# A change to a kernel

A Trainium2 kernel in raw Bass. Each change is traced through the code before it is run; then its result is given, and at the end why.

## The inputs

From the reference program:

~~~python
kernel_name = 'mk_xattn_ffn_d4_seqx_r8_f6d955'
~~~

The reference program's inputs, by name, type and shape:

~~~text
x: float32 [4, 512, 128]
ctx_1024: float32 [4, 32, 128]
mask_Bx1xS2_if1: int32 [4, 1, 32]
mask_BxSxS2_if1: int32 [4, 512, 32]
L0_xattn_Wq: float32 [128, 128]
L0_xattn_Wk: float32 [128, 128]
L0_xattn_Wv: float32 [128, 128]
L0_xattn_Wo: float32 [128, 128]
L0_ffn_gate_w: float32 [128, 8]
L0_ffn_fc_w: float32 [8, 128, 512]
L0_ffn_proj_w: float32 [8, 512, 128]
L1_xattn_Wq: float32 [128, 128]
L1_xattn_bq: float32 [128]
L1_xattn_Wk: float32 [128, 128]
L1_xattn_bk: float32 [128]
L1_xattn_Wv: float32 [128, 128]
L1_xattn_bv: float32 [128]
L1_ffn_Wr: float32 [128, 8]
L1_ffn_br: float32 [8]
L1_ffn_W1: float32 [8, 128, 256]
L1_ffn_b1: float32 [8, 256]
L1_ffn_W2: float32 [8, 256, 128]
L1_ffn_b2: float32 [8, 128]
L2_xattn_Wq: float32 [128, 1024]
L2_xattn_Wkv: float32 [128, 2048]
L2_xattn_Wout: float32 [1024, 128]
L2_xattn_bout: float32 [128]
L2_ffn_w1: float32 [512, 128]
L2_ffn_conv_w: float32 [512, 1, 3]
L2_ffn_conv_b: float32 [512]
L2_ffn_w2: float32 [128, 512]
L3_xattn_Wq: float32 [128, 128]
L3_xattn_bq: float32 [128]
L3_xattn_Wk: float32 [128, 128]
L3_xattn_bk: float32 [128]
L3_xattn_Wv: float32 [128, 128]
L3_xattn_bv: float32 [128]
L3_xattn_Wo: float32 [128, 128]
L3_xattn_bo: float32 [128]
L3_ffn_w_gate: float32 [128, 8]
L3_ffn_w_gate_up: float32 [8, 128, 1024]
L3_ffn_w_down: float32 [8, 512, 128]
~~~

## The kernel

This version passes the check below. Parts that the changes do not touch are left out, as marked.

~~~python
from contextlib import ExitStack
import concourse.bass as bass
from concourse import mybir
F32 = mybir.dt.float32
F32R = mybir.dt.float32r
BF16 = mybir.dt.bfloat16
I32 = mybir.dt.int32
ACT = mybir.ActivationFunctionType
ALU = mybir.AluOpType
AX = mybir.AxisListType
P = 128
B, S, D = 4, 512, 128
# ... lines 13 to 16 left out
TILES = B * S // P
BT = S // P
GROUPS = 2
GT = TILES // GROUPS
GB = B // GROUPS
E, TOPK = 8, 2
# ... lines 23 to 25 left out
NT = (GT * P * TOPK + E * (P - 1)) // P
# ... lines 27 to 55 left out
def build(nc, p0, p1, p3, cols, rows, bias, x, mask0, mask3, fc0, pj0, fc1, pj1, fc3, pj3,
          wkv, wq2, wout2, w1t, w2t, cw, out):
    ctx = ExitStack()
    with ctx:
        def sb(name, shape, dt):
            return ctx.enter_context(nc.sbuf_tensor(name, shape, dt))
        def sem(name):
            return ctx.enter_context(nc.semaphore(name))
# ... lines 64 to 69 left out
        bank = [ctx.enter_context(nc.psum_tensor(f"bank{i}", [P, 512], F32)) for i in range(8)]
# ... lines 71 to 73 left out
        ones_bf = sb("ones_bf", [P, P], BF16)
# ... lines 75 to 138 left out
        gates = sb("gates", [P, TOPK, TILES], F32)
# ... lines 140 to 143 left out
        slot_f = sb("slot_f", [P, TOPK, GT], F32)
        slot_i = sb("slot_i", [P, TOPK, TILES], I32)
# ... lines 146 to 222 left out
        in_w0, in_mask0 = (
            sem(n) for n in ("in_w0", "in_mask0"))
        in_x = [sem(f"in_x{g}") for g in range(GROUPS)]
        in_raw = [sem(f"in_raw{i}") for i in range(RAW)]
        zeroed, const_ready, pool_chain, dve_chain = (
            sem(n) for n in ("zeroed", "const_ready", "pool_chain", "dve_chain"))
        zeros_ready, xn_ready = (
            sem(n) for n in ("zeros_ready", "xn_ready"))
        setup_mm, setup_evac, m_evac, ctx4_ready, mrow_ready = (
            sem(n) for n in ("setup_mm", "setup_evac", "m_evac", "ctx4_ready", "mrow_ready"))
        xt_mm, xt_ready = (
            sem(n) for n in ("xt_mm", "xt_ready"))
        s_mm, s_sub, s_exp, pt_mm, pt_ready = (
            sem(n) for n in ("s_mm", "s_sub", "s_exp", "pt_mm", "pt_ready"))
        o_mm, o_norm, ot_mm, ot_ready, wo_mm, x_added = (
            sem(n) for n in ("o_mm", "o_norm", "ot_mm", "ot_ready", "wo_mm", "x_added"))
        lg_mm, both_ready, rank_mm, routed, dl_ready, ex_ready = (
            sem(n) for n in ("lg_mm", "both_ready", "rank_mm", "routed", "dl_ready", "ex_ready"))
        scattered = [sem(f"scattered{g}") for g in range(GROUPS)]
        y_stored = [sem(f"y_stored{i}") for i in range(RING)]
        gathered = [[sem(f"gathered{g}{k}") for k in range(TOPK)] for g in range(GROUPS)]
        x_loaded = [sem(f"x_loaded{i}") for i in range(RING)]
        w_split = sem("w_split")
        ex_t, ex_xh, ex_xl, ex_up, ex_act = (
            sem(n) for n in ("ex_t", "ex_xh", "ex_xl", "ex_up", "ex_act"))
        ex_ht, ex_hh, ex_hl, ex_dn, ex_y = (
            sem(n) for n in ("ex_ht", "ex_hh", "ex_hl", "ex_dn", "ex_y"))
        stored = sem("stored")
        in_w1, in_w3, in_col, in_row, in_bias, in_rows, in_mask3, in_l2, in_ff2 = (
            sem(n) for n in ("in_w1", "in_w3", "in_col", "in_row", "in_bias", "in_rows", "in_mask3", "in_l2", "in_ff2"))
        s1_mm, s1_evac, s2_mm, s2_evac, s2_act, r_mm, r_evac = (
            sem(n) for n in ("s1_mm", "s1_evac", "s2_mm", "s2_evac", "s2_act", "r_mm", "r_evac"))
        a1_s, a1_sub, a1_exp, a1_p, a1_pt, a1_ptc, a1_o, a1_added = (
            sem(n) for n in ("a1_s", "a1_sub", "a1_exp", "a1_p", "a1_pt", "a1_ptc", "a1_o", "a1_added"))
        x2_n, x2_t, x2_xl, x2_q, x2_m, x2_e, x2_o, x2_ot, x2_otc, x2_y, x2_yc, x2_mm, x2_added = (
            sem(n) for n in ("x2_n", "x2_t", "x2_xl", "x2_q", "x2_m", "x2_e", "x2_o", "x2_ot", "x2_otc", "x2_y", "x2_yc",
                             "x2_mm", "x2_added"))
        fs_sum, fs_mm, fs_ready = (sem(n) for n in ("fs_sum", "fs_mm", "fs_ready"))
        f2_xq, f2_xt, f2_xh, f2_xl, f2_h, f2_z, f2_zq, f2_qt, f2_qtc, f2_dn, f2_added = (
            sem(n) for n in ("f2_xq", "f2_xt", "f2_xh", "f2_xl", "f2_h", "f2_z", "f2_zq", "f2_qt", "f2_qtc",
                             "f2_dn", "f2_added"))
        ex_mul = sem("ex_mul")
        experts_known = sem("experts_known")
        bias_split, bias_out, rows_out, in_key_rows, sel_ready, fs_read, fs_taps = (
            sem(n) for n in ("bias_split", "bias_out", "rows_out", "in_key_rows", "sel_ready", "fs_read", "fs_taps"))
        combined = sem("combined")
        N_W1, N_W3 = 2 * E, 4 * E
        N_D3, N_U3 = N_W3 + E, N_W3 + 2 * E
        mask3_i = XNR[0:PARTS + K, :, :].rearrange("p t d -> p (t d)").bitcast(I32)
        bias1 = bias_rows[:, 0:E * 256].rearrange("i (e f) -> i e f", e=E)
        bias2 = bias_rows[:, E * 256:].rearrange("i (e f) -> i e f", e=E)
        bias_flat = bias_dram.rearrange("i p c -> i (p c)")
        oT = wkv_s[:, INNER:2 * INNER].rearrange("p (c r) -> p c r", c=IC)
        kq = wkv_s[:, 0:INNER]
        zq = w1_s[:, :].bitcast(BF16).rearrange("p (i f) -> p i f", i=2)
        def y_banks_of(layer):
            return [bank[7]] if layer["up"] > layer["f"] else [bank[7], bank[3]]
        block = ctx.enter_context(nc.Block())
        @block.sync
        def _(sp):
            x_v = x.rearrange("(g t p) d -> g p t d", g=GROUPS, p=P)
            sp.dma_start(X[:, 0:GT, :], x_v[0]).then_inc(in_x[0], 16)
            sp.dma_start(w0[:, :], p0).then_inc(in_w0, 16)
            sp.dma_start(mask0_i[:, :, :], mask0).then_inc(in_mask0, 16)
            sp.dma_start(X[:, GT:TILES, :], x_v[1]).then_inc(in_x[1], 16)
            sp.dma_start(bias_s[:, :], bias).then_inc(in_bias, 16)
            sp.dma_start(col[:, :], cols).then_inc(in_col, 16)
            sp.dma_start(row[:, :], rows).then_inc(in_row, 16)
            sp.dma_start(w1[:, :], p1).then_inc(in_w1, 16)
            sp.dma_start(w3[:, :], p3).then_inc(in_w3, 16)
            def load_weights(n0, matrices):
                for i, (src, width) in enumerate(matrices):
                    n = n0 + i
                    if n >= RAW:
                        sp.wait_ge(w_split, n - RAW + 1)
                    dst = raw[:, n % RAW, 0:width]
                    if src.shape[0] != P:
                        src = src.rearrange("(c p) d -> p c d", p=P)
                        dst = dst.rearrange("p (c d) -> p c d", d=D)
                    sp.dma_start(dst, src).then_inc(in_raw[n % RAW], 16)
            sp.wait_ge(zeros_ready, 1)
            for g in range(GROUPS):
                sp.dma_start(xs_tiles[g].rearrange("t p d -> p t d"),
                             zeros[:, :].unsqueeze(1).broadcast_to([P, NT, D])).then_inc(zeroed, 16)
            load_weights(0, [(w[e], 512) for e in range(E) for w in (fc0, pj0)])
            def experts(layer):
                base = layer * SLOTS
                def load(g, t, s):
                    sp.dma_start(xrow[s][:, :],
                                 xs_tiles[g][bass.ds(t - g * NT, 1)].rearrange("a p d -> p (a d)")).then_inc(x_loaded[s], 16)
                def store(g, t, s):
                    sp.wait_ge(ex_y, t + base + 1)
# ... lines 315 to 322 left out
                sp.wait_ge(scattered[0], 16 * TOPK * GT * (layer + 1))
                if layer:
# ... lines 325 to 330 left out
                while t < SLOTS:
                    ends = [e for e in (NT, NT + LAG, SLOTS) if e > t]
                    rounds = (ends[0] - t) // RING if t % RING == 0 else 0
                    if t == NT:
                        sp.wait_ge(scattered[1], 16 * TOPK * GT * (layer + 1))
# ... lines 336 to 380 left out
        def _(pool):
# ... lines 382 to 387 left out
            pool.sem_inc(zeros_ready, 1)
# ... lines 389 to 392 left out
            pool.memset(ones_bf[:, :], 1.0)
# ... lines 394 to 398 left out
            link(pool.affine_select(out=head_mask[:, :], in_=head_mask[:, :], compare_op=ALU.is_ge, fill=0.0,
                                    base=0, pattern=[[-DK, H]], channel_multiplier=1))
            link(pool.affine_select(out=head_mask[:, :], in_=head_mask[:, :], compare_op=ALU.is_ge, fill=0.0,
                                    base=DK - 1, pattern=[[DK, H]], channel_multiplier=-1))
            link(pool.affine_select(out=chunk_mask[:, :], in_=chunk_mask[:, :], compare_op=ALU.is_ge, fill=0.0,
                                    base=0, pattern=[[-K, HPC]], channel_multiplier=1))
            link(pool.affine_select(out=chunk_mask[:, :], in_=chunk_mask[:, :], compare_op=ALU.is_ge, fill=0.0,
                                    base=K - 1, pattern=[[K, HPC]], channel_multiplier=-1))
            link(pool.affine_select(out=before_bf[:, :], in_=ones_bf[:, :], compare_op=ALU.is_ge, fill=0.0,
                                    base=-1, pattern=[[1, P]], channel_multiplier=-1))
            bm = batch_mask[:, :].rearrange("p (b k) -> p b k", b=B)
            link(pool.affine_select(out=bm, in_=bm, compare_op=ALU.is_ge, fill=0.0,
                                    base=0, pattern=[[-K, B], [0, K]], channel_multiplier=1))
            link(pool.affine_select(out=bm, in_=bm, compare_op=ALU.is_ge, fill=0.0,
                                    base=K - 1, pattern=[[K, B], [0, K]], channel_multiplier=-1))
            link(pool.affine_select(out=late[:, :], in_=late[:, :], compare_op=ALU.is_ge, fill=0.0,
                                    base=-K, pattern=[[0, 1]], channel_multiplier=1))
            pool.iota(expert_i[:, :], [[-1, E]], base=E, channel_multiplier=0)
            pool.iota(tile_i[:, :, :], [[1, NT], [0, E]], base=0, channel_multiplier=0).then_inc(const_ready, 1)
            pool.wait_ge(const_ready, 1)
            pool.tensor_copy(prefer[:, :], expert_i[:, :])
            pool.tensor_copy(tile_no[:, :, :], tile_i[:, :, :])
            pool.tensor_copy(ident_bf[:, :], ident[:, :])
            for scan in (inc_a[:, :], inc_b[:, :], ahead_a[:, :, :, :], ahead_b[:, :, :, :]):
                ins = pool.memset(scan, 0.0)
            link(ins)
            pool.sem_inc(const_ready, 1)
            def split(n0, matrices):
                for i, dst in enumerate(matrices):
                    n = n0 + i
                    src = raw[:, n % RAW, 0:dst.shape[2]]
                    pool.wait_ge(in_raw[n % RAW], 16 * (n // RAW + 1))
                    link(pool.tensor_copy(dst[:, 0, :], src))
                    pool.tensor_tensor(dst[:, 1, :], src, dst[:, 0, :].bitcast(F32),
                                       ALU.subtract).then_inc(w_split, 1)
            def scatter(r):
                g = r % GROUPS
                if r == 0:
                    pool.wait_ge(zeroed, 16 * GROUPS)
                pool.wait_ge(routed, r + 1)
                for k in range(TOPK):
                    for j in range(GT):
                        t = g * GT + j
                        pool.indirect_dma_start(
                            out=xs_dram[g], out_offset=bass.IndirectOffsetOnAxis(ap=slot_i[:, k, t:t + 1], axis=0),
                            in_=XNR[:, t, :], in_offset=None).then_inc(scattered[g], 16)
            def gather(m):
                g = m % GROUPS
                for i in range(RING):
                    pool.wait_ge(y_stored[i], 16 * (m // GROUPS * uses(SLOTS, i) + uses((g + 1) * NT, i)))
                for k, dst in enumerate((XNR[:, g * GT:(g + 1) * GT, :], YG[g][:, :, :])):
                    for j in range(GT):
                        t = g * GT + j
                        pool.indirect_dma_start(
                            out=dst[:, j, :], out_offset=None, in_=ys_dram[g],
                            in_offset=bass.IndirectOffsetOnAxis(ap=slot_i[:, k, t:t + 1], axis=0)).then_inc(gathered[g][k], 16)
            split(0, [w[:, e, :, :] for e in range(E) for w in (WA, WB)])
            w1_halves = [WC[:, e, :, c:c + 256] for e in range(E) for c in (0, 256)]
            split(N_W1, w1_halves[:-RAW])
            scatter(0)
            scatter(1)
            split(N_W3 - RAW, w1_halves[-RAW:])
            link(pool.memset(score_rows[:, :, :], 0.0))
            pool.affine_select(out=score_rows[:, :, :].rearrange("p b (h k) -> p (b h) k", h=H),
                               in_=score_rows[:, :, :].rearrange("p b (h k) -> p (b h) k", h=H),
                               compare_op=ALU.not_equal, fill=1.0, base=-PARTS, pattern=[[0, B * H], [-1, K]],
                               channel_multiplier=1).then_inc(sel_ready, 1)
            gather(0)
            gather(1)
            scatter(2)
            scatter(3)
            gather(2)
            gather(3)
            pool.wait_ge(ex_dn, 2 * SLOTS)
            split(N_W3, [WC[:, e, :, :] for e in range(E)])
            pool.wait_ge(x2_added, 1)
            split(N_D3, [WB[:, e, :, :] for e in range(E)])
            pool.wait_ge(f2_added, TILES)
            split(N_U3, [WA[:, e, :, :] for e in range(E)])
            scatter(4)
            scatter(5)
            gather(4)
            gather(5)
        @block.scalar
        def _(act):
            def evac_xt(n, batches=range(B)):
                for q in batches:
                    act.wait_ge(xt_mm, turn_of(n, q) + 1)
                    act.activation(XT[:, q * BT:(q + 1) * BT, :], bank[4 + q][:, :].rearrange("p (t c) -> p t c", c=P),
                                   ACT.Copy).then_inc(xt_ready, 1)
            def setup(i):
# ... lines 490 to 510 left out
            def experts(layer):
                L = MOE[layer]
                f = L["f"]
                nc_f = f // P
                base = layer * SLOTS
# ... lines 516 to 625 left out
        def _(dve):
# ... lines 627 to 666 left out
            def mask_row():
                dve.wait_ge(in_mask0, 16)
                dve.tensor_scalar(mrow, mask0_i[:, :, :].unsqueeze(2).broadcast_to([1, B, H, K]),
# ... lines 670 to 678 left out
            def keys(i):
# ... lines 680 to 683 left out
                else:
# ... lines 685 to 687 left out
                    dve.tensor_copy(bq_cols[:, :, :].rearrange("p a b -> p (a b)")[:, 0::B + 1], bq3.broadcast_to([P, B]))
                    link(dve.tensor_scalar(kT[:, :, :], kps, bk3, None, ALU.add))
                for b in range(B):
                    dve.tensor_tensor(kbd[:, b, :, :], kT[:, b, :].unsqueeze(1).broadcast_to([P, H, K]),
                                      head_mask[:, :].unsqueeze(2).broadcast_to([P, H, K]), ALU.mult).then_inc(setup_evac, 1)
# ... lines 693 to 696 left out
            def values(i):
                dve.wait_ge(setup_mm, (i + 1) * (B + 2))
                for b in range(B):
                    v = bank[3][:, b * P:(b + 1) * P].rearrange("p (c h d) -> p c h d", c=HC, h=HPC)
                    dve.tensor_tensor(VB[:, b, :, 0:HPC * DK].rearrange("p c (h d) -> p c h d", h=HPC), v,
                                      chunk_mask[:, :].unsqueeze(1).unsqueeze(3).broadcast_to([P, HC, HPC, DK]), ALU.mult)
                    ins = dve.tensor_copy(VB[:, b, :, HPC * DK:VW], chunk_mask[:, :].unsqueeze(1).broadcast_to([P, HC, HPC]))
                ins.then_inc(setup_evac, 1)
            def attention(a):
                for s in range(TILES + 6):
                    if s < TILES:
# ... lines 708 to 710 left out
                        dve.tensor_tensor(PR[:, s % 2, :].rearrange("p (h k) -> p h k", h=H), sc,
                                          smax[:, s % 2, :].unsqueeze(2).broadcast_to([P, H, K]),
# ... lines 713 to 723 left out
                    if 0 <= j < TILES:
# ... lines 725 to 727 left out
                        dve.tensor_tensor(ON[:, j % 2, :].rearrange("p (c h d) -> p c h d", c=HC, h=HPC),
                                          o[:, :, 0:HPC * DK].rearrange("p c (h d) -> p c h d", h=HPC),
                                          rsum[:, j % 2, :].rearrange("p (c h) -> p c h", c=HC).unsqueeze(3)
                                          .broadcast_to([P, HC, HPC, DK]), ALU.mult).then_inc(o_norm, 1)
# ... lines 732 to 740 left out
            def router(layer, g):
                r = layer * GROUPS + g
# ... lines 743 to 746 left out
                if layer == 1:
                    link(dve.tensor_tensor(lg[:, :, :], logits, br_all[:, :].unsqueeze(1).broadcast_to(flat), ALU.add))
                else:
                    link(dve.tensor_copy(lg[:, :, :], logits))
                pref = prefer[:, :].unsqueeze(1).broadcast_to(flat)
                def first_of_max(src, mx, onehot):
                    link(dve.tensor_reduce(mx[:, :], src, AX.X, ALU.max))
                    link(dve.tensor_tensor(cand[:, :, :], src, mx[:, :].unsqueeze(2).broadcast_to(flat), ALU.is_equal))
                    link(dve.tensor_tensor(cand[:, :, :], cand[:, :, :], pref, ALU.mult))
                    link(dve.tensor_reduce(c1[:, :], cand[:, :, :], AX.X, ALU.max))
                    link(dve.tensor_tensor(onehot[:, :, :], cand[:, :, :], c1[:, :].unsqueeze(2).broadcast_to(flat),
# ... lines 758 to 768 left out
                dve.tensor_tensor(dl[:, :, :], lg[:, :, :], m1[:, :].unsqueeze(2).broadcast_to(flat), ALU.subtract)
                dve.tensor_tensor(de[:, :], m2[:, :], m1[:, :], ALU.subtract).then_inc(dl_ready, 1)
                dve.wait_ge(rank_mm, r + 1)
                rank, count = bank[2 * g + 1][:, 0:GT * E], bank[2 * g + 1][:, GT * E:(GT + 1) * E]
                link(dve.tensor_scalar(cnt[:, :], count, 1.0 / P, (P - 1) / P - 0.5 + 0.5 / P, ALU.mult, ALU.add))
# ... lines 774 to 780 left out
                link(dve.tensor_tensor(place[:, :, :], rank.rearrange("p (t e) -> p t e", e=E),
                                       start_f[:, :].unsqueeze(1).broadcast_to(flat), ALU.add))
# ... lines 783 to 787 left out
                link(dve.tensor_tensor(le[:, :, :], tile_no[:, :, :],
                                       inc_a[0:1, PAD:].unsqueeze(1).broadcast_to(tiles), ALU.is_ge))
# ... lines 790 to 802 left out
            def experts(layer):
                L = MOE[layer]
                f = L["f"]
                nc_f = f // P
                base = layer * SLOTS
# ... lines 808 to 819 left out
                def y_copy(t, s, turn):
                    if layer or not isinstance(turn, int) or turn:
                        dve.wait_ge(y_stored[s], 16 * (layer * uses(SLOTS, s)) + 16 * turn)
# ... lines 823 to 851 left out
            def combine(m):
                g = m % GROUPS
                for k, src in enumerate((XNR[:, g * GT:(g + 1) * GT, :], YG[g][:, :, :])):
# ... lines 855 to 859 left out
                    if k < TOPK - 1:
# ... lines 861 to 863 left out
            def setup1():
                dve.wait_ge(in_col, 16)
                dve.wait_ge(s1_mm, 1)
                dve.tensor_scalar(kT[:, :, :], bank[6][:, 0:P].rearrange("p (b k) -> p b k", b=B), bk1, None,
                                  ALU.add).then_inc(s1_evac, 1)
# ... lines 869 to 873 left out
                dve.sem_inc(s1_evac, 1)
            def attention1_softmax(g):
# ... lines 876 to 880 left out
                link(dve.tensor_tensor(PR[:, 1, columns].rearrange("p (b t k) -> p b t k", b=GB, t=BT),
                                       bank[0][:, columns].rearrange("p (b t k) -> p b t k", b=GB, t=BT),
                                       r1[:, g * GB:(g + 1) * GB, :].unsqueeze(2).broadcast_to([P, GB, BT, K]), ALU.add))
                link(dve.tensor_reduce(top, pr, AX.X, ALU.max))
                dve.tensor_tensor(sc, pr, top.unsqueeze(2).broadcast_to([P, GT, K]), ALU.subtract).then_inc(a1_sub, 1)
# ... lines 886 to 890 left out
                dve.tensor_tensor(pr, sc, total.unsqueeze(2).broadcast_to([P, GT, K]), ALU.mult).then_inc(a1_p, 1)
            def attention1_add(g):
                batches = range(g * GB, (g + 1) * GB)
                for b in batches:
                    dve.wait_ge(a1_o, b + 1)
                    xv = X[:, b * BT:(b + 1) * BT, :]
                    dve.tensor_tensor(xv, xv, bank[4 + b][:, :].rearrange("p (t d) -> p t d", d=D),
                                      ALU.add).then_inc(a1_added, 1)
                dve.wait_ge(a1_added, batches[-1] + 1)
# ... lines 900 to 905 left out
            def quantise_x(first, count):
                def of_batches(a):
                    return a.rearrange("p (b t) d -> p b t d", b=B)[:, :, first:first + count, :]
                tiles = [b * BT + i for b in range(B) for i in range(first, first + count)]
# ... lines 910 to 926 left out
                for j, t in enumerate(tiles):
                    dve.tensor_scalar(XQ[:, t, :], XQ[:, t, :], ROUND, qinv[:, j:j + 1], ALU.subtract, ALU.mult).then_inc(f2_xq, 1)
            def xattn2():
# ... lines 930 to 945 left out
                link(dve.tensor_tensor(e16[:, :, :], e16[:, :, :],
                                       sum16[:, :].unsqueeze(1).broadcast_to([P, 2, HL]), ALU.mult))
# ... lines 948 to 950 left out
                dve.tensor_tensor(heads(attn2[:, :]), heads(vall[:, :]),
                                  s16[:, :].unsqueeze(2).broadcast_to([P, HL, DL]), ALU.mult)
                link(dve.tensor_tensor(heads(kq), heads(vsum[:, :]),
                                       e16[:, 1, :].unsqueeze(2).broadcast_to([P, HL, DL]), ALU.mult))
                dve.tensor_tensor(attn2[:, :], attn2[:, :], kq, ALU.add).then_inc(x2_o, 1)
                for b in range(B):
                    t = b * BT
                    dve.tensor_tensor(X[:, t + 1:t + BT, :], X[:, t + 1:t + BT, :],
                                      U[:, b, :].unsqueeze(1).broadcast_to([P, BT - 1, D]), ALU.add)
# ... lines 960 to 992 left out
            def ffn2():
# ... lines 994 to 1015 left out
                def add(p):
                    dve.wait_ge(f2_dn, p + 1)
                    for i in (2 * p, 2 * p + 1):
                        dve.scalar_tensor_tensor(out=X[:, i, :], in0=bank[7][:, i % 2 * D:(i % 2 + 1) * D], scalar=zinv[:, i:i + 1],
                                                 in1=X[:, i, :], op0=ALU.mult, op1=ALU.add).then_inc(f2_added, 1)
# ... lines 1021 to 1026 left out
                for p in range(TILES // 2 + 2):
# ... lines 1028 to 1037 left out
                    if p >= 3:
                        dve.wait_ge(f2_added, 2 * p - 4)
                        pair_stats(p - 3)
                dve.wait_ge(f2_added, TILES)
# ... lines 1042 to 1051 left out
            dve.tensor_copy(ctx4[:, :, :, :], ctxT.rearrange("p (b k) -> p b k", b=B).unsqueeze(2)
                            .broadcast_to([P, B, HPC, K])).then_inc(ctx4_ready, 1)
            dve.wait_ge(in_x[1], 16)
            for t in half(1):
                ins = dve.bn_stats(stats[:, t, :], X[:, t, :])
            link(ins)
            ln_aggregate(everything)
            mask_row()
            ln_rstd(TILES)
            ln_scale(everything, XNR[:, :, :], xn_ready)
            values(0)
            split_biases()
            attention(0)
            dve.wait_ge(const_ready, 2)
            for g in range(GROUPS):
                router(0, g)
            setup1()
            experts(0)
            XN0, XN1 = XNR[:, 0:GT, :], XNR[:, GT:TILES, :]
            combine(0)
            layer_norm(half(0), XN0, xn_ready)
            weight_sums()
            attention1_softmax(0)
            combine(1)
            attention1_add(0)
            layer_norm(everything, XNR[:, :, :], xn_ready)
            router(1, 0)
            attention1_softmax(1)
            attention1_add(1)
            layer_norm(half(1), XN1, xn_ready)
            router(1, 1)
            experts(1)
            combine(GROUPS)
            keys(1)
            mean_value()
            masked_result()
            dve.wait_ge(s2_evac, 2)
            split_taps()
            combine(GROUPS + 1)
            xattn2()
            ffn2()
            attention(1)
            for g in range(GROUPS):
                router(2, g)
            experts(2)
            for g in range(GROUPS):
# ... lines 1098 to 1103 stand in the diff
                ev = i * (B + 1)
                for b in range(B):
                    batch_keys = kbd[:, b, :, :].rearrange("p h k -> p (h k)")
                    pe.wait_ge(setup_evac, ev + b + 1)
                    if b >= 2:
                        pe.wait_ge(m_evac, i * B + b - 1)
                    pe.matmul(bank[1 + b % 2][:, :], wq, batch_keys, start=True, stop=True).then_inc(setup_mm, 1)
                    if i:
                        ins = pe.matmul(bank[4][0:B, :], bq_cols[:, b, :], batch_keys, start=(b == 0), stop=(b == B - 1))
                        if b == B - 1:
                            ins.then_inc(r_mm, 1)
                pe.wait_ge(ctx4_ready, 1)
                for b in range(B):
                    dst = bank[3][:, b * P:(b + 1) * P]
                    ins = pe.matmul(dst, ctx4[:, b, :, :].rearrange("p h k -> p (h k)"), wv, start=True, stop=(i == 0))
                    if i:
                        ins = pe.matmul(dst, ones_row[:, :], bv3, start=False, stop=True)
                ins.then_inc(setup_mm, 1)
            def setup1():
                pe.wait_ge(in_w1, 16)
                pe.wait_ge(in_col, 16)
                pe.wait_ge(in_row, 16)
                pe.matmul(bank[6][:, 0:P], wk1, ctxT, start=True, stop=True).then_inc(s1_mm, 1)
                pe.wait_ge(s1_evac, 1)
                keys = kT[:, :, :].rearrange("p b k -> p (b k)")
                pe.matmul(bank[4][:, 0:P], wq1, keys, start=True, stop=True).then_inc(s1_mm, 1)
                pe.matmul(bank[5][:, 0:P], bq1.broadcast_to([P, P]), keys, start=True, stop=True)
                pe.matmul(bank[5][:, P:P + E], ones_row[:, :], br1, start=True, stop=True).then_inc(s1_mm, 1)
                for b in range(B):
                    dst = bank[7][0:K, b * D:(b + 1) * D]
                    pe.matmul(dst, ctxT[:, b * K:(b + 1) * K], wv1, start=True, stop=False)
                    ins = pe.matmul(dst, ones_row[:, 0:K], bv1, start=False, stop=True)
                ins.then_inc(s1_mm, 1)
            def attention1_scores(n, g):
                if g == 1:
                    pe.wait_ge(fs_read, 1)
                for j in range(g * GT, (g + 1) * GT):
                    b = j // BT
                    pe.wait_ge(xt_ready, turn_of(n, b) + 1)
                    ins = pe.matmul(bank[0][:, j * K:(j + 1) * K], XT[:, j, :], M1[:, b, :], start=True, stop=True)
                ins.then_inc(a1_s, 1)
            def attention1_values(g):
# ... lines 1146 to 1178 left out
            def masked_result():
                pe.wait_ge(s2_evac, 1)
                for b in range(B):
                    dst = bank[5][:, b * D:(b + 1) * D]
                    pe.matmul(dst, ident[:, b * K:b * K + 1].broadcast_to([P, P]), vo[:, :], start=True, stop=False)
# ... lines 1184 to 1212 left out
            def taps():
                pe.wait_ge(in_ff2, 64)
                for j in range(TAPS):
                    ins = pe.matmul(bank[1 + j][:, :], ident[0:TAPS, j:j + 1].broadcast_to([TAPS, P]), cw_s[:, :],
                                    start=True, stop=True)
                ins.then_inc(fs_taps, 1)
            def means():
                pe.wait_ge(fs_sum, 1)
                pe.matmul(bank[0][:, GT * K:GT * K + 2], ones_f[:, :], wmean[:, 0, 0:2], start=True, stop=True).then_inc(fs_mm, 1)
            def ffn2():
                def turn_x(b):
                    if b:
                        pe.wait_ge(f2_xl, b)
                    pe.wait_ge(f2_xq, TILES - B + b + 1)
                    for j in range(BT):
                        ins = pe.transpose(bank[6][:, j * P:(j + 1) * P], XQ[:, b * BT + j, :], ident[:, :])
                    ins.then_inc(f2_xt, 1)
                def up(i):
                    b, at = i // BT, i % BT * P
                    pe.wait_ge(f2_xl, b + 1)
                    if i >= 4:
                        pe.wait_ge(f2_z, i - 3)
                    dst = bank[i % 4][:, :]
                    for j in range(TAPS):
                        for k, (v, w) in enumerate(((xqh, w1c_h), (xqh, w1c_l), (xql, w1c_h))):
                            pe.matmul(dst, v[:, b % 2, at + j:at + j + P], w[:, j, :], start=(j == 0 and k == 0), stop=False)
                    pe.matmul(dst, ones_bf[0:PARTS, :], cb[:, :], start=False, stop=True).then_inc(f2_h, 1)
                def turn(i):
                    pe.wait_ge(f2_zq, i + 1)
                    if i >= 2:
                        pe.wait_ge(f2_qtc, i - 1)
                    zb = bank[4 + i % 2][:, 0:F2 // 2].bitcast(BF16)
                    for c in range(F2C):
                        ins = pe.transpose(zb[:, c * P:(c + 1) * P], zq[:, i % 2, c * P:(c + 1) * P], ident_bf[:, :])
                    ins.then_inc(f2_qt, 1)
                def down(p):
                    if p:
                        pe.wait_ge(f2_added, 2 * p)
                    for i in (2 * p, 2 * p + 1):
                        pe.wait_ge(f2_qtc, i + 1)
                        for c in range(F2C):
                            ins = pe.matmul(bank[7][:, i % 2 * D:(i % 2 + 1) * D], zqT[:, i % 2, c, :], w2q[:, c, :],
                                            start=(c == 0), stop=(c == F2C - 1))
# ... lines 1256 to 1261 stand in the diff
                        turn_x(p // 2 + 1)
                    if p < TILES // 2:
                        up(2 * p)
                    if p >= 2:
                        down(p - 2)
                    if p < TILES // 2:
                        up(2 * p + 1)
                    if 1 <= p <= TILES // 2:
                        turn(2 * p - 2)
                        turn(2 * p - 1)
            def transposes(n, batches=range(B)):
                for q in batches:
                    for j in range(BT):
                        pe.wait_ge(xn_ready, turn_of(n, q) * BT + j + 1)
                        ins = pe.transpose(bank[4 + q][:, j * P:(j + 1) * P], XNR[:, q * BT + j, :], ident[:, :])
                    ins.then_inc(xt_mm, 1)
            def attention(a, n):
                def tokens_out(q):
                    pe.wait_ge(xt_ready, turn_of(n, q) + 1)
                def scores(s):
                    b = s // BT
                    tokens_out(b)
                    if s >= 2:
                        pe.wait_ge(s_sub, a * TILES + s - 1)
                    pe.matmul(bank[s % 2][:, :], XT[:, s, :], M[:, b, :], start=True, stop=False)
                    if a == 0:
                        ins = pe.matmul(bank[s % 2][:, :], ones_row_bf[:, :], mrow[:, b, :, :].rearrange("p h k -> p (h k)"),
                                        start=False, stop=True)
                    else:
                        ins = pe.matmul(bank[s % 2][:, :], mfill[:, s * P:(s + 1) * P], score_rows[:, b, :], start=False, stop=True)
# ... lines 1292 to 1297 stand in the diff
                        pe.wait_ge(setup_evac, (a + 1) * (B + 1))
                    if 0 <= j < TILES:
                        pe.wait_ge(s_exp, a * TILES + j + 1)
                        if j >= 2:
                            pe.wait_ge(pt_ready, a * TILES + j - 1)
                        for c in range(HC):
                            ins = pe.transpose(bank[2 + j % 2][:, c * P:(c + 1) * P], PR[:, j % 2, c * P:(c + 1) * P], ident[:, :])
                        ins.then_inc(pt_mm, 1)
                    j = s - 2
                    if 0 <= j < TILES:
                        b = j // BT
                        pe.wait_ge(pt_ready, a * TILES + j + 1)
                        if j < 2:
                            tokens_out(j)
                        else:
                            pe.wait_ge(o_norm, a * TILES + j - 1)
                        for c in range(HC):
                            ins = pe.matmul(bank[4 + j % 2][:, c * VW:(c + 1) * VW], PT[:, j % 2, c, :], VB[:, b, c, :],
                                            start=True, stop=True)
                        ins.then_inc(o_mm, 1)
                    if s + 1 < TILES:
                        scores(s + 1)
                    j = s - 3
                    if 0 <= j < TILES:
                        pe.wait_ge(o_norm, a * TILES + j + 1)
                        if j:
                            pe.wait_ge(ot_ready, a * TILES + j)
                        else:
                            tokens_out(2)
                        pe.transpose(bank[6][:, 0:P], ON[:, j % 2, :], ident[:, :]).then_inc(ot_mm, 1)
                    j = s - 4
                    if 0 <= j < TILES:
                        pe.wait_ge(ot_ready, a * TILES + j + 1)
                        if j:
                            pe.wait_ge(x_added, a * TILES + j)
                        else:
                            tokens_out(3)
                        if a == 0:
                            ins = pe.matmul(bank[7][:, 0:D], OT[:, j % 2, :], wo0, start=True, stop=True)
                        else:
                            pe.matmul(bank[7][:, 0:D], OT[:, j % 2, :], wo3, start=True, stop=False)
                            ins = pe.matmul(bank[7][:, 0:D], ones_bf[0:PARTS, :], bo_rows[:, :], start=False, stop=True)
                        ins.then_inc(wo_mm, 1)
# ... lines 1341 to 1347 left out
            def ranks(layer, g):
                pe.wait_ge(both_ready, layer * GROUPS + g + 1)
                rank, count = bank[2 * g + 1][:, 0:GT * E], bank[2 * g + 1][:, GT * E:(GT + 1) * E]
                pe.matmul(rank, before_bf[:, :], both[:, g, :, :].rearrange("p t e -> p (t e)"), start=True, stop=False)
                pe.matmul(rank, ones_bf[:, :], ahead_a[:, g, PAD - 1:-1, :].rearrange("p t e -> p (t e)"),
                          start=False, stop=True)
                pe.matmul(count, ones_bf[:, :], ahead_a[:, g, PAD + GT - 1, :], start=True, stop=True).then_inc(rank_mm, 1)
            def router(layer, n, gate_w):
                for g in range(GROUPS):
                    logits(n, g, gate_w)
                for g in range(GROUPS):
                    ranks(layer, g)
            def experts(layer, up, dn):
                L = MOE[layer]
                f, fu = L["f"], L["up"]
                nc_f = f // P
                base = layer * SLOTS
                y_banks = y_banks_of(L)
                def tr_x(t, s4, turn):
                    pe.wait_ge(x_loaded[s4], 16 * (layer * uses(SLOTS, s4)) + 16 * (turn + 1))
                    if layer or not isinstance(t, int) or t:
                        pe.wait_ge(ex_xl, t + base)
                    pe.transpose(bank[6][:, 0:P], xrow[s4][:, :], ident[:, :]).then_inc(ex_t, 1)
                def up_mm(t, s, e, waited=False):
                    if not waited:
                        pe.wait_ge(ex_xl, t + base + 1)
                    for k in range(fu // f):
                        wh, wl = (up[k][:, bass.ds(e, 1), i, 0:f].rearrange("p a f -> p (a f)") for i in range(2))
                        dst = bank[2 * k + s][:, 0:f]
                        pe.matmul(dst, xh[s][:, :], wh, start=True, stop=False)
                        pe.matmul(dst, xh[s][:, :], wl, start=False, stop=False)
                        ins = pe.matmul(dst, xl[s][:, :], wh, start=False, stop=not L["bias"])
                        if L["bias"]:
                            ins = pe.matmul(dst, ones_bf[0:PARTS, :], bias1[:, bass.ds(e, 1), :].rearrange("p a f -> p (a f)"),
                                            start=False, stop=True)
                    ins.then_inc(ex_up, 1)
                def tr_h(t, s):
                    if fu > f:
                        pe.wait_ge(ex_mul, t + 1)
                    else:
                        pe.wait_ge(ex_act, t + base + 1)
                    for c in range(nc_f):
                        ins = pe.transpose(bank[4 + s][:, c * P:(c + 1) * P], hb[s][:, c * P:(c + 1) * P], ident[:, :])
                    ins.then_inc(ex_ht, 1)
                def dn_mm(t, s, e):
                    pe.wait_ge(ex_hl, t + base + 1)
                    if layer or not isinstance(t, int) or t >= len(y_banks):
                        pe.wait_ge(ex_y, t + (base + 1 - len(y_banks)))
                    y = y_banks[s % len(y_banks)][:, 0:2 * D]
                    for c in range(nc_f):
                        w = dn[:, bass.ds(e, 1), :, c * P:(c + 1) * P].rearrange("p a k d -> p (a k) d")
                        pe.matmul(y, hh[s][:, c, :], w, start=(c == 0), stop=False, skip_group_check=True)
                        ins = pe.matmul(y, hl[s][:, c, :], w, start=False, stop=(c == nc_f - 1), skip_group_check=True)
                    if L["bias"]:
                        ins = pe.matmul(y[:, 0:D], ones_bf[0:PARTS, :], bias2[:, bass.ds(e, 1), :].rearrange("p a f -> p (a f)"),
                                        start=False, stop=True, skip_group_check=True)
                    ins.then_inc(ex_dn, 1)
                def experts_of(t, count):
                    _, values = nc.values_load_multi_w_load_instructions(
                        eid_i[0:1, bass.ds(t, count)], engines=[mybir.EngineType.PE], min_val=0, max_val=E - 1,
# ... lines 1408 to 1413 stand in the diff
                up_mm(0, 0, e0)
                tr_x(2, 2, 0)
                up_mm(1, 1, e1)
                tr_h(0, 0)
                def step(i, u, ids):
                    t = RING * i + u
                    tr_x(t + 3, (u + 3) % RING, i + (u + 3) // RING)
                    up_mm(t + 2, u % 2, ids[u + 2], waited=True)
                    tr_h(t + 1, (u + 1) % 2)
                    dn_mm(t, u % 2, ids[u])
                ids = experts_of(0, RING + 2)
                for u in range(RING):
                    step(0, u, ids)
                with pe.Fori(1, ROUNDS) as i:
                    ids = experts_of(RING * i, RING + 2)
                    for u in range(RING):
                        step(i, u, ids)
                ids = experts_of(ROUNDS * RING, SLOTS - ROUNDS * RING)
                for u in range(STEPS % RING):
                    step(ROUNDS, u, ids)
                up_mm(SLOTS - 1, (SLOTS - 1) % 2, ids[-1])
                tr_h(SLOTS - 2, (SLOTS - 2) % 2)
                dn_mm(SLOTS - 3, (SLOTS - 3) % 2, ids[-3])
                tr_h(SLOTS - 1, (SLOTS - 1) % 2)
                dn_mm(SLOTS - 2, (SLOTS - 2) % 2, ids[-2])
                dn_mm(SLOTS - 1, (SLOTS - 1) % 2, ids[-1])
            pe.wait_ge(const_ready, 1)
            pe.wait_ge(in_w0, 16)
            keys(wk0)
            setup(0, wq0, wv0)
            transposes(0)
            pe.wait_ge(mrow_ready, 1)
            attention(0, 0)
            router(0, 1, gate0)
            setup1()
            pe.wait_ge(w_split, 2 * E)
            experts(0, [WA], WB)
            taps()
            pe.wait_ge(s1_evac, 2)
            transposes(2, range(GB))
            means()
            attention1_scores(2, 0)
            attention1_values(0)
            logits(3, 0, gate1)
            transposes(2, range(GB, B))
            ranks(1, 0)
            attention1_scores(2, 1)
            attention1_values(1)
            logits(3, 1, gate1)
            ranks(1, 1)
            pe.wait_ge(in_rows, 32)
            pe.wait_ge(w_split, 4 * E)
            experts(1, [WC[:, :, :, 0:256]], WC[:, :, :, 256:512])
            pe.wait_ge(in_w3, 16)
            keys(wk3)
            setup2()
            masked_result()
# ... lines 1471 to 1476 stand in the diff
            attention(1, 4)
            router(2, 5, gate3)
            pe.wait_ge(w_split, 7 * E)
            experts(2, [WC, WA], WB)
def kernel(**inputs):
    import numpy as _np
    import concourse.bacc as _bacc
    from concourse import mybir as _mybir
    from concourse.bass_utils import run_bass_kernel_spmd as _run
    a = {k: _np.asarray(v) for k, v in inputs.items()}
    ctxT = a["ctx_1024"].reshape(-1, 128).T
    columns = [a[k][:, None] for k in ("L1_xattn_bq", "L1_xattn_bk", "L3_xattn_bq", "L3_xattn_bk")]
    arrays = {
        "p0": _np.concatenate([ctxT, a["L0_xattn_Wk"].T, a["L0_xattn_Wq"], a["L0_xattn_Wv"].T, a["L0_xattn_Wo"].T,
                               a["L0_ffn_gate_w"]], axis=1),
        "p1": _np.concatenate([a["L1_xattn_Wk"].T, a["L1_xattn_Wq"], a["L1_xattn_Wv"].T, a["L1_ffn_Wr"]], axis=1),
        "p3": _np.concatenate([a["L3_xattn_Wk"], a["L3_xattn_Wq"].T, a["L3_xattn_Wv"], a["L3_xattn_Wo"],
                               a["L3_ffn_w_gate"]], axis=1),
        "cols": _np.concatenate(columns, axis=1),
        "rows": _np.concatenate([a["L1_xattn_bv"], a["L3_xattn_bv"], a["L2_xattn_bout"],
                                 a["L1_ffn_br"]])[None],
        "bias": _np.concatenate([a["L1_ffn_b1"].reshape(-1), a["L1_ffn_b2"].reshape(-1),
                                 a["L2_ffn_conv_b"], a["L3_xattn_bo"]]).reshape(128, -1),
        "x": a["x"].reshape(-1, 128),
        "mask0": a["mask_Bx1xS2_if1"].reshape(1, 4, 32),
        "mask3": a["mask_BxSxS2_if1"].reshape(-1, 32).T,
        "fc0": a["L0_ffn_fc_w"],
        "pj0": a["L0_ffn_proj_w"],
        "fc1": a["L1_ffn_W1"],
        "pj1": a["L1_ffn_W2"],
        "fc3": a["L3_ffn_w_gate_up"],
        "pj3": a["L3_ffn_w_down"],
        "wkv": a["L2_xattn_Wkv"],
        "wq2": a["L2_xattn_Wq"],
        "wout2": a["L2_xattn_Wout"],
        "w1t": a["L2_ffn_w1"].T,
        "w2t": a["L2_ffn_w2"].T,
        "cw": a["L2_ffn_conv_w"][:, 0, :].T,
    }
    nc = _bacc.Bacc("TRN2", target_bir_lowering=False, num_devices=1)
    args, maps = [], {}
    for name, v in arrays.items():
# ... lines 1519 to 1525 left out
~~~

## The check

Each version is built for the chip and then run in the instruction-level simulator with its race detector on. The run must end, and the outputs must be finite and agree with the reference within bounds. A version can fail by a data race, a semaphore race, a deadlock, NaN or inf, wrong values, a read of memory that it has not written, or a refusal by the build. The simulator fills memory that was never written with NaN and refuses most reads of bytes that still belong to an earlier tile.

## Change 1, to the kernel above

~~~diff
--- before.py
+++ after.py
@@ -1098,6 +1098,10 @@
                 combine(2 * GROUPS + g)
         @block.tensor
         def _(pe):
+            def warm(count):
+                for _ in range(count):
+                    pe.matmul(bank[7][:, :], ones_bf[:, :], ones_bf[:, :].unsqueeze(1).broadcast_to([P, 4, P]),
+                              start=True, stop=True)
             def keys(wk):
                 pe.matmul(bank[0][:, 0:P], wk, ctxT, start=True, stop=True).then_inc(setup_mm, 1)
             def setup(i, wq, wv):
@@ -1256,6 +1260,8 @@
                     ins.then_inc(f2_dn, 1)
                 pe.wait_ge(fs_ready, 1)
                 pe.wait_ge(const_ready, 2)
+                pe.wait_ge(f2_xq, TILES - B)
+                warm(30)
                 turn_x(0)
                 for p in range(TILES // 2 + 2):
                     if p % 2 == 0 and p // 2 + 1 < B:
@@ -1292,6 +1298,8 @@
                     ins.then_inc(s_mm, 1)
                 pe.wait_ge(m_evac, (a + 1) * B)
                 scores(0)
+                tokens_out(3)
+                warm(18)
                 for s in range(TILES + 5):
                     j = s - 1
                     if j == 0:
@@ -1408,6 +1416,9 @@
                         skip_runtime_bounds_check_because="the numbers are clamped where they are made", bass_reorder=False)
                     return values
                 pe.wait_ge(experts_known, GROUPS * (layer + 1))
+                if layer != 1:
+                    pe.wait_ge(scattered[0], 16 * TOPK * GT * layer + 16 * 9)
+                warm(20)
                 e0, e1 = experts_of(0, 2)
                 tr_x(0, 0, 0)
                 tr_x(1, 1, 0)
@@ -1471,6 +1482,8 @@
             setup(1, wq3, wv3)
             xattn2()
             ffn2()
+            pe.wait_ge(f2_added, TILES)
+            warm(20)
             transposes(4)
             pe.wait_ge(in_key_rows, 16)
             pe.wait_ge(mrow_ready, 2)
~~~

### Trace

**Step 1, the hunks.**
- Hunk 1 adds `warm(count)`. Each matmul reads `ones_bf` twice and writes all of `bank[7]`, 512 fp32 columns, with no increment.
- Hunk 2 (`ffn2`) adds a wait `f2_xq >= TILES - B` = 12 and `warm(30)` before `turn_x(0)`.
- Hunk 3 (`attention`) adds `tokens_out(3)` and `warm(18)` after `scores(0)`.
- Hunk 4 (`experts`) adds, for layers 0 and 2, a wait on `scattered[0]` at `16*TOPK*GT*layer + 16*9`. For every layer it adds `warm(20)`.
- Hunk 5 adds a wait `f2_added >= TILES` and `warm(20)` before `transposes(4)`.

**Step 2, are the operands of `warm` legal and written?** The stationary operand is [128,128] bf16. The moving operand is [128,4,128] with a zero step, so 512 columns. The output is 512 fp32, exactly one 2 KiB bank, which is the Trainium skill's PSUM limit for one matmul. `ones_bf` is filled by `pool.memset(ones_bf[:, :], 1.0)`. The chained `affine_select` into `before_bf` reads it before `const_ready` is raised, and the PE program opens with `pe.wait_ge(const_ready, 1)`. No later write to `ones_bf` is printed. With `start=True, stop=True` and finite operands the result is 128 everywhere, so no NaN arises. What remains is who else needs `bank[7]` at each of the four places.

**Step 3, `attention`.** `transposes(n)` for q = 3 writes `bank[7]`, and ScalarE drains it with `evac_xt`, which raises `xt_ready`. `tokens_out(3)` waits for `turn_of(n, 3) + 1`, which is that drain. Could the earlier wait stall? The transposes for all four batches are already issued, so `xt_mm` does not depend on anything after the wait. ScalarE's surrounding program is left out; `evac_xt(n)` as printed goes over all four batches in one loop. The next real writer of `bank[7]` is the `wo0`/`wo3` matmul on the PE, and matmuls complete in program order, with `start=True` overwriting. For a = 1 the same holds with n = 4. Nothing is lost here.

**Step 4, after `ffn2`.** DVE reads `bank[7]` in `add(p)` and raises `f2_added` once per tile, 16 in all. The wait for 16 covers p = 7, the last pair. The following `transposes(4)` overwrites `bank[7]` from the PE itself. That use is covered.

**Step 5, before `turn_x(0)`.** `quantise_x` raises `f2_xq` per tile. The old first wait is 16 - 4 + 0 + 1 = 13, so waiting for 12 earlier adds no cycle. At 12, the last four tiles need not be finished, and the result counted by `x2_mm` may still await its read. Is that result in `bank[7]`? The PE body of `xattn2` and lines 960 to 992 are left out, so this stays open and the verdict does not rest on it.

**Step 6, `experts`, layer 0: who still owns `bank[7]`?** The PE program is `router(0, 1, gate0)`, `setup1()`, `pe.wait_ge(w_split, 2 * E)`, `experts(0, [WA], WB)`. In `setup1` the last group is `dst = bank[7][0:K, b * D:(b + 1) * D]` for b = 0..3, columns 0 to 511, ending in `ins.then_inc(s1_mm, 1)`. These are layer 1's value projections, the fourth `s1_mm`. Some engine must copy them out. The PE waits for `s1_evac >= 2` only after `experts(0)` and `taps()`.

The waits between that write and the new `warm(20)` are these:
- `w_split >= 16`: raised by pool's `split`, which depends on weight loads only.
- `experts_known >= 2`: the raising line is omitted. It belongs to routing, and DVE runs `router(0, 0)` and `router(0, 1)` before its own `setup1()`.
- `scattered[0] >= 0 + 144`: raised by pool's `scatter(0)`, which needs `zeroed` and `routed >= 1`, and again comes from routing ahead of `setup1()`.

Does the PE's own `pe.wait_ge(s1_evac, 1)` help? It is met by DVE's `kT` copy out of `bank[6]`, and the PE takes it before it even writes `bank[7]`. It says nothing about the fourth result.

**Step 7, following that further.** Before the change the next PE write of `bank[7]` was `dn_mm(0)`. It comes after `pe.wait_ge(ex_hl, t + base + 1)`, and thus after expert work that the evacuating engines reach following their `setup1` part. The new warm matmuls stand before `tr_x(0)`, outside that chain. All 20 of them write rows 0 to 127 and columns 0 to 511, covering every byte of the value projection. The reader's exact lines (869 to 873, or ScalarE's) are omitted, but whether it is DVE or ScalarE, no printed wait comes back from its read to the PE. The Trainium skill's PSUM page says that a TensorE write against another engine's read in one bank and quadrant is a collision. If the warm write lands first, the values become 128 instead. The long scatter delay makes a real overlap less likely in time, but it is not an ordering edge. This is an unordered write after read.

**Step 8, the `scattered[0]` wait.** `scatter(0)` issues 2 × 8 = 16 indirect DMAs, each adding 16, up to 256. The PE waits for 144, an intermediate value. The skill's DMA page says that two DMAs in flight on one semaphore may fill each other's count, so different sets of increments can reach 144. The printed waits of the passing code on this semaphore use the full 256 per layer. The PE uses the new wait for delay only and still has `x_loaded` for data. It is nevertheless a second suspect, as a semaphore race. For layer 2 the threshold is 512 + 144 = 656 of 768, with the same shape. It cannot hang, because 16 DMAs come each time.

**Step 9, layers 1 and 2 of `warm(20)`.** For layer 1, the last use of `bank[7]` by attention is b = 3, read in `attention1_add(1)`. DVE runs that before `router(1, 1)`, so `experts_known >= 4` follows it. For layer 2, `x_added` reads precede `router(2, g)` on DVE, so 6 follows them. Only layer 0 has a use of the bank placed after routing.

**Step 10, weighing.** The strongest fault is at layer 0: `setup1`'s projection in `bank[7]` is overwritten with no wait on its evacuation. It follows from the printed waits on any schedule, whether or not the times overlap. The partial count of 144 sits immediately before it and could be reported as a semaphore race if the detector judges DMA increments that way. The `xattn2` bank question is unresolved. The forecast is a data race on `bank[7]`.

Verdict before the run: it fails with a data race (chance of passing: 20 in 100).

### Result

The version failed with a semaphore race.

~~~text
SemaphoreRace: PE (I-5436) waits for semaphore $140 scattered0 >= 144, which can be met by Pool (I-1130) (incremented it to 16), Pool (I-1133) (incremented it to 32), Pool (I-1136) (incremented it to 48), Pool (I-1139) (incremented it to 64), Pool (I-1142) (incremented it to 80), Pool (I-1145) (incremented it to 96), Pool (I-1148) (incremented it to 112), Pool (I-1151) (incremented it to 128), Pool (I-1154) (incremented it to 144) and also by Pool (I-1151) (incremented it to 128), Pool (I-1154) (incremented it to 144), Pool (I-1157) (incremented it to 160), Pool (I-1160) (incremented it to 176), Pool (I-1163) (incremented it to 192), Pool (I-1166) (incremented it to 208), Pool (I-1169) (incremented it to 224), Pool (I-1172) (incremented it to 240), Pool (I-1175) (incremented it to 256): on hardware the wait may pass after either.
~~~

## Trying a fix

Step 8 found it: PE I-5436 waits for 144, while Pool I-1130 to I-1175 take `scattered0` to 256. Only the full per-layer count names definite DMAs. Step 7's overwrite needs another bank: `bank[6]` is already free for `tr_x(0)`. Step 5's open reader likely ends at `x2_added`.

~~~diff
--- before.py
+++ after.py
@@ -1099,7 +1099,7 @@
         @block.tensor
         def _(pe):
-            def warm(count):
+            def warm(count, at=7):
                 for _ in range(count):
-                    pe.matmul(bank[7][:, :], ones_bf[:, :], ones_bf[:, :].unsqueeze(1).broadcast_to([P, 4, P]),
+                    pe.matmul(bank[at][:, :], ones_bf[:, :], ones_bf[:, :].unsqueeze(1).broadcast_to([P, 4, P]),
                               start=True, stop=True)
             def keys(wk):
@@ -1262,4 +1262,5 @@
                 pe.wait_ge(const_ready, 2)
                 pe.wait_ge(f2_xq, TILES - B)
+                pe.wait_ge(x2_added, 1)
                 warm(30)
                 turn_x(0)
@@ -1418,6 +1419,6 @@
                 pe.wait_ge(experts_known, GROUPS * (layer + 1))
                 if layer != 1:
-                    pe.wait_ge(scattered[0], 16 * TOPK * GT * layer + 16 * 9)
-                warm(20)
+                    pe.wait_ge(scattered[0], 16 * TOPK * GT * (layer + 1))
+                warm(20, 6)
                 e0, e1 = experts_of(0, 2)
                 tr_x(0, 0, 0)
~~~

The waits become 256 and 768, all increments issued up to that layer; later scatters follow expert work that PE must first do. In `experts`, `bank[6]` has lost its setup reader through `s1_evac >= 1`, so the value projection survives. The risks are omitted readers of either bank, and `x2_added`, whose raising line is left out: raised too early it would not cover a reader, raised too late it would deadlock. A pass is likelier than not. Chance of passing: 80 in 100.

The patched version passed the check.

The run confirms that the full count cures the reported race; the patched version was not run on a chip. It gives up the start of `warm(20)` at a count worth nine of sixteen scatters: at layers 0 and 2 it now follows them all. No run tested alone the move to `bank[6]` or the wait on `x2_added`. The latter guesses at left-out lines, may be needless order, and may hold `warm(30)` back further than the wait on `f2_xq` does.

## Why change 1 failed

A wait below the full sum of the DMA increments in flight does not name which DMAs are done when an increment left out is ordered neither after the wait nor after the increments that it counts; the Trainium skill's DMA page gives the rule. `scatter(0)` issues its 16 DMAs with no wait between them, so the seven increments above 144 are ordered neither after the PE's wait nor after the nine that it counts.

The reported race harms no data on a chip: `warm` reads only `ones_bf`, and `tr_x` still waits for `x_loaded`, behind SP's full count. The overwrite of `bank[7]` is a separate matter.

The trace in hindsight. Step 8 had the fault, and step 10 then ranked it second, with "if the detector judges DMA increments that way". That ranking was the mistake. In `experts` the wait on `scattered[0]` stands directly before `warm(20)`, so the PE meets it before any warm write to `bank[7]` there. The check names a semaphore race as a failure in itself, whatever the wait is used for. Step 8's remark that the PE uses it "for delay only" bears on harm to data, not on the verdict.

The `bank[7]` suspicion of steps 6 and 7 is likely sound, but no run shows it as a failure. The patched version avoids it in `experts` by warming in `bank[6]`, whose setup result is read before `s1_evac` reaches 1. Step 10's "on any schedule" rests also on lines 869 to 873, left out. Step 5's question stays open: the patched version passed with a further wait there.

To carry over. When a wait is added on a semaphore that several DMAs in flight raise, count the increments outstanding. A threshold that leaves out an increment ordered neither after the wait nor after the increments that it counts fails as a semaphore race, even if the wait only delays work.
